# A change to a kernel

A Trainium2 kernel in raw Bass. Each change is traced through the code before it is run; then its result is given, and at the end why.

## The inputs

From the reference program:

~~~python
kernel_name = 'mk_flamingo_gated_d4_seqx_r4_de1ee5'
~~~

The reference program's inputs, by name, type and shape:

~~~text
x: float32 [8, 256, 256]
ctx_1024: float32 [8, 256, 256]
mask_Bx1xSxS2_ik1: int32 [8, 1, 256, 256]
g_xattn: float32 [4]
g_ffn: float32 [4]
L0_ffn_routing_token: float32 [256]
L0_ffn_light_gamma: float32 [256]
L0_ffn_light_w1: float32 [256, 128]
L0_ffn_light_b1: float32 [128]
L0_ffn_light_w2: float32 [128, 256]
L0_ffn_light_b2: float32 [256]
L0_ffn_heavy_gamma: float32 [256]
L0_ffn_heavy_w1: float32 [256, 1024]
L0_ffn_heavy_b1: float32 [1024]
L0_ffn_heavy_w2: float32 [1024, 256]
L0_ffn_heavy_b2: float32 [256]
L1_xattn_Wq: float32 [256, 256]
L1_xattn_bq: float32 [256]
L1_xattn_Wk: float32 [256, 256]
L1_xattn_bk: float32 [256]
L1_xattn_Wv: float32 [256, 256]
L1_xattn_bv: float32 [256]
L1_xattn_Wo: float32 [256, 256]
L1_xattn_bo: float32 [256]
L1_ffn_Wr: float32 [256, 8]
L1_ffn_W1: float32 [8, 256, 1024]
L1_ffn_b1: float32 [8, 1024]
L1_ffn_W2: float32 [8, 1024, 256]
L1_ffn_b2: float32 [8, 256]
L2_xattn_W_q: float32 [256, 256]
L2_xattn_W_k: float32 [256, 256]
L2_xattn_W_v: float32 [256, 256]
L2_xattn_W_o: float32 [256, 256]
L2_xattn_b_o: float32 [256]
L2_ffn_norm_weight: float32 [256]
L2_ffn_gate_w: float32 [8, 256]
L2_ffn_w1: float32 [8, 512, 256]
L2_ffn_b1: float32 [8, 512]
L2_ffn_w2: float32 [8, 256, 512]
L2_ffn_b2: float32 [8, 256]
L3_xattn_Wq: float32 [256, 256]
L3_xattn_bq: float32 [256]
L3_xattn_Wkv: float32 [256, 512]
L3_xattn_bkv: float32 [512]
L3_xattn_Wo: float32 [256, 256]
L3_xattn_bo: float32 [256]
L3_ffn_w1: float32 [1024, 256]
L3_ffn_conv_w: float32 [1024, 1, 3]
L3_ffn_conv_b: float32 [1024]
L3_ffn_w2: float32 [256, 1024]
~~~

## The kernel

This version passes the check below. Parts that the changes do not touch are left out, as marked.

~~~python
from contextlib import ExitStack
import numpy as np
import concourse.bass as bass
from concourse import mybir
F32 = mybir.dt.float32
F32R = mybir.dt.float32r
BF16 = mybir.dt.bfloat16
I32 = mybir.dt.int32
U32 = mybir.dt.uint32
ALU = mybir.AluOpType
ACT = mybir.ActivationFunctionType
AX = mybir.AxisListType
ds = bass.ds
P = 128
B, S, D = 8, 256, 256
HEADS, DH = 16, 16
T = B * S
TILES = T // P
KC = D // P
GROUPS = T // 512
PAIRS = HEADS // 2
STEPS = B * PAIRS
QUADS = STEPS // 2
LAYERS = 4
# ... lines 25 to 31 left out
KEY, TIMES_V, BACK = 3, 4, 5
# ... lines 33 to 35 left out
NJ = {0: 9, 1: 8, 2: 4}
# ... lines 37 to 40 left out
FED = {0: T // P, 1: 2 * T // P, 2: 2 * T // P, 3: T // P}
# ... lines 42 to 67 left out
def build(nc, io, upto=8):
    ctx = ExitStack()
    with ctx:
# ... lines 71 to 210 left out
        def biases(l, e):
            return bb[:, place(e) * BIAS:place(e) * BIAS + D + NJ[l] * P]
# ... lines 213 to 217 left out
        PS = ctx.enter_context(nc.psum_tensor("PS", [P, 8, 512], F32))
# ... lines 219 to 222 left out
        padded = sem("padded")
# ... lines 224 to 233 left out
        mt_done, row_in = sem("mt_done"), sem("row_in", 4)
        nat_mm, max_done = sem("nat_mm"), sem("max_done")
        maxT_mm = sem("maxT_mm")
        sc_mm, exp_done = sem("sc_mm"), sem("exp_done")
        pv_mm, pv_done = sem("pv_mm"), sem("pv_done")
# ... lines 239 to 248 left out
        y_mm, y_done = {0: sem("y0_mm"), 3: sem("y3_mm")}, sem("y_done", LAYERS)
# ... lines 250 to 264 left out
        ffn = lambda l: 2 * l + 1 < upto
        def ln_ready(l, u):
# ... lines 267 to 270 left out
            return y_done[l - 1], FED[l - 1]
# ... lines 272 to 284 left out
        def fed(l):
            return (yo_done, NT * l) if l in (1, 2) else (y_done[l], FED[l])
# ... lines 287 to 294 left out
        def _(sp):
# ... lines 296 to 315 left out
            def load_ternary():
                sp.wait_ge(y_done[2], 24)
# ... lines 318 to 326 left out
            for l in lo_l:
# ... lines 328 to 364 left out
                if l == 0:
                    sp.wait_ge(v_done, GROUPS)
                    sp.dma_start(wslots[:, 0:KC * NJ[0] * P].rearrange("p (c h) -> p c h", c=KC),
                                 io["W1_0"].rearrange("(c p) h -> p c h", p=P)).then_inc(w0_in, 16)
                    sp.wait_ge(sc_mm, 2 * PAIRS)
                    sp.dma_start(wslots[:, KC * NJ[0] * P:W0].rearrange("p (j d) -> p j d", d=D),
                                 io["W2_0"].rearrange("(j p) d -> p j d", p=P)).then_inc(w0_in, 16)
                if not ffn(l):
# ... lines 373 to 385 left out
                    n0 = NT * (l - 1)
                    def load_tile(i, p):
                        sp.wait_ge(xg_mm, n0 + i - AHEAD + 1 if i < AHEAD + 2 else n0 + i - 1)
                        sp.dma_start(xg[:, p], home(i)).then_inc(xg_in[p], 16)
                    def store_tile(i, p):
                        sp.wait_ge(yo_done, n0 + i + 1)
                        sp.dma_start(ys[P * i:P * (i + 1), :], yo[:, p]).then_inc(ys_out[p], 16)
                    for i in range(AHEAD - 3):
                        store_tile(i, i % 2)
                    for i in range(AHEAD, NT):
                        if i in LATE:
                            n = LATE.index(i)
                            sp.wait_ge(late_in[n], 16 * (LATE[n + 1] - i) * l)
                        load_tile(i, i % 2)
                        if 0 <= i - 2 * AHEAD - 2 < GROUPS:
                            load_ctx(i - 2 * AHEAD - 2)
                        store_tile(i - 3, (i - 3) % 2)
                    load_proj(l + 1)
                    for i in range(NT - 3, NT):
                        store_tile(i, i % 2)
            if upto == 8:
                for g in range(GROUPS):
                    sp.wait_ge(y_done[3], 4 * (g + 1))
                    sp.dma_start(io["out"].rearrange("(t p) d -> p t d", p=P)[:, 4 * g:4 * g + 4, :],
                                 x_res[:, 4 * g:4 * g + 4, :]).then_inc(out_done, 16)
                sp.wait_ge(out_done, 16 * GROUPS)
            else:
                if upto % 2:
                    sp.wait_ge(xo_done[upto // 2], OUT[upto // 2])
                else:
                    sp.wait_ge(*ln_ready(upto // 2, upto))
                sp.dma_start(io["out"].rearrange("(t p) d -> p t d", p=P), x_res[:]).then_inc(out_done, 16)
                sp.wait_ge(out_done, 16)
        @block.gpsimd
        def _(pool):
            nc.gpsimd.memset(zero[:], 0.0).then_inc(padded, 1)
            def pad_v():
                nc.gpsimd.memset(v_heads(0, TILES)[:, :, :, DH:DH + 1], 1.0).then_inc(padded, 1)
                nc.gpsimd.memset(vpad[:, :, HEADS * (DH + 1):], 0.0).then_inc(padded, 1)
            pad_v()
            def load_expert(l, e):
                slot, h = e % 2, NJ[l] * P
                nc.gpsimd.dma_start(w_raw(e)[:, 0:KC * h].rearrange("p (c h) -> p c h", c=KC),
                                    io[f"W1_{l}"][e * D:(e + 1) * D, :].rearrange("(c p) h -> p c h", p=P)
                                    ).then_inc(w_in[slot], 16)
                nc.gpsimd.dma_start(w_raw(e)[:, KC * h:2 * KC * h].rearrange("p (j d) -> p j d", d=D),
                                    io[f"W2_{l}"][e * h:(e + 1) * h, :].rearrange("(j p) d -> p j d", p=P)
                                    ).then_inc(w_in[slot], 16)
            def load_stack(l, b, at):
                of, h = (1, 0)[at // 2], at % 2
                if at == 0 and b >= SLOTS:
                    pool.wait_ge(sc_mm, 2 * STEPS * l + 2 * PAIRS * (b - SLOTS + 1))
                if at == 0 and b == SLOTS - 1:
                    for g in range(GROUPS):
                        pool.wait_ge(*stored(k_out, l, g))
                if at == 0 and b < SLOTS:
                    nc.gpsimd.dma_start(stack[MAXROW:MAXROW + 65:64, b % SLOTS, 1].rearrange("p c n -> p (c n)"),
                                        io["ones_rows"]).then_inc(stack_in[b % SLOTS], 16)
                pool.wait_ge(*stored((q_out, k_out)[of], l, b // 2))
                rows = lambda r, n: stack[64 * h + DH * r:64 * h + DH * (r + n), b % SLOTS, of]
                part = parts[of, h][:, :, b * S:(b + 1) * S]
                first, both = (0, 1) if of else (2, 0)
                nc.gpsimd.dma_start(rows(first, 1), part[0:DH]).then_inc(stack_in[b % SLOTS], 16)
                nc.gpsimd.dma_start(rows(both, 2), part).then_inc(stack_in[b % SLOTS], 16)
            def scale_bo(l):
                pool.wait_ge(wproj_in, PROJ_IN[l])
                pool.wait_ge(gates, 1)
                nc.gpsimd.tensor_scalar(bob[:], bob[:], tg[:, l:l + 1], None, ALU.mult).then_inc(bias_scaled, 1)
            def add_bo(l, b):
                if b == 0:
                    pool.wait_ge(bias_scaled, 2 + l)
                    pool.wait_ge(xn_ready, GROUPS * (2 * l + 1))
                x = x_res[:, 2 * b:2 * b + 2, :]
                nc.gpsimd.tensor_tensor(x, x, bob[:].unsqueeze(1).broadcast_to([P, 2, D]), ALU.add).then_inc(bias_added, 1)
            def put_rows(l, n):
                j, c, b = QUADS * l + n, 2 * n % PAIRS, 2 * n // PAIRS
                pool.wait_ge(mt_done, j + 1)
                nc.gpsimd.dma_start(stack[MAXROW:MAXROW + 65:64, b % SLOTS, 0, c:c + 2, :].rearrange("p c n -> p (c n)"),
                                    mt[:, j % 4, :]).then_inc(row_in[j % 4], 16)
            for l in lo_l:
                if l:
                    pool.wait_ge(*fed(l - 1))
                    pad_v()
                if l in (1, 2) and ffn(l):
                    if l == 1:
                        pool.wait_ge(y_mm[0], GROUPS * NJ[0])
                        pool.wait_ge(sc_mm, 2 * STEPS)
                    else:
                        pool.wait_ge(y_done[1], FED[1])
                    for e in range(2):
                        load_expert(l, e)
                if l == 0:
                    def make_mask(b):
                        pool.wait_ge(mask_in[b % 2], 32 * (b // 2 + 1))
                        nc.gpsimd.tensor_scalar(mask_b[:, b], stage_i[:, b % 2], 0.0, MASKED, ALU.is_equal, ALU.mult
                                                ).then_inc(mask_done, 1)
                    for g in range(GROUPS):
                        pool.wait_ge(khi_done, g + 1)
                        if g >= 2:
                            pool.wait_ge(*stored(k_out, 0, g - 2))
                        nc.gpsimd.tensor_tensor(k_lo(g), ctx_at(g), k_hi(g).bitcast(F32), ALU.subtract
                                                ).then_inc(klo_done, 1)
                        if g == 0:
                            make_mask(0)
                        if g == 2:
                            for at in range(4):
                                load_stack(0, 0, at)
                    make_mask(1)
                    pool.wait_ge(v0_in, 16)
                    for g in range(GROUPS):
                        nc.gpsimd.tensor_copy(v_heads(4 * g, 4)[:, :, :, 0:DH],
                                              v_in[:, 4 * g:4 * g + 4, :].rearrange("p t (h d) -> p t h d", d=DH)
                                              ).then_inc(v_done, 1)
                else:
                    for at in range(4):
                        load_stack(l, 0, at)
                for at in range(3):
                    load_stack(l, 1, at)
                for n in range(QUADS):
                    if l == 0 and n % 2 == 1 and n // 2 + 2 < B:
                        make_mask(n // 2 + 2)
                    put_rows(l, n)
                    if l and n == 3:
                        scale_bo(l)
                    if l and 4 <= n < 4 + B:
                        add_bo(l, n - 4)
                    if (n + 7) // 4 < B:
                        load_stack(l, (n + 7) // 4, (n + 3) % 4)
                if l == 3 and ffn(3):
                    pool.wait_ge(o_done, QUADS * 4)
                    for j, c in enumerate(CONV_PE):
                        for tap in range(3):
                            nc.gpsimd.tensor_scalar(diag(j, tap), ident[:], col("conv_w", tap * NJ3 + c), None, ALU.mult
                                                    ).then_inc(diag_done, 1)
                if l == 0 and ffn(0):
                    pool.wait_ge(w0_in, 32)
                    w1 = wslots[:, 0:KC * NJ[0] * P].rearrange("p (c h) -> p c h", c=KC)
                    for c in range(KC):
                        nc.gpsimd.tensor_scalar(w1[:, c, 0:P], w1[:, c, 0:P], col("gamma_l", c), None, ALU.mult
                                                ).then_inc(w0_scaled, 1)
                        nc.gpsimd.tensor_scalar(w1[:, c, P:], w1[:, c, P:], col("gamma_h", c), None, ALU.mult
                                                ).then_inc(w0_scaled, 1)
                    for w in range(2):
                        pool.wait_ge(w0h_done, w + 1)
                        at = slice(w * W0 // 2, (w + 1) * W0 // 2)
                        nc.gpsimd.tensor_tensor(w0l[:, at], wslots[:, at], w0h[:, at].bitcast(F32), ALU.subtract
                                                ).then_inc(w0l_done, 1)
                    pool.wait_ge(later_in, 64)
                    nc.gpsimd.tensor_tensor(b2b[:, 0, :], b2b[:, 0, :], b2b[:, 1, :], ALU.add).then_inc(bias_scaled, 1)
                    pool.wait_ge(bias_scaled, 1)
                    nc.gpsimd.tensor_scalar(b2b[:, 0, :], b2b[:, 0, :], tg[:, 4:5], None, ALU.mult).then_inc(bias_scaled, 1)
                    pool.wait_ge(bias_scaled, 2)
                    pool.wait_ge(xn_ready, 2 * GROUPS)
                    for g in range(GROUPS):
                        x = x_res[:, 4 * g:4 * g + 4, :]
                        nc.gpsimd.tensor_tensor(x, x, b2b[:, 0, :].unsqueeze(1).broadcast_to([P, 4, D]), ALU.add
                                                ).then_inc(bias_added, 1)
                if l in (1, 2) and ffn(l):
                    n = 2 * KC * NJ[l] * P
                    def load_biases(e):
                        nc.gpsimd.dma_start(biases(l, e), io[f"b_{l}"][e * P:(e + 1) * P, :]).then_inc(bias_in, 16)
                    def split(e):
                        slot = e % 2
                        w, wh, wl = w_raw(e)[:, 0:n], w_hi(e)[:, 0:n], w_lo(e)[:, 0:n]
                        pool.wait_ge(w_in[slot], 32 * (EXPERTS // 2 * (l - 1) + e // 2 + 1))
                        nc.gpsimd.tensor_tensor(wh, w, zero[:].broadcast_to([P, n]), ALU.add).then_inc(split_hi, 1)
                        pool.wait_ge(split_hi, SPLITS * (l - 1) + 2 * CUTS + e - 1)
                        pool.wait_ge(bias_in, 16 * (EXPERTS * (l - 1) + e + 1))
                        nc.gpsimd.tensor_tensor(wl, w, wh.bitcast(F32), ALU.subtract).then_inc(split_done, 1)
                    def fetch(e):
                        if e == 2:
                            pool.wait_ge(split_done, EXPERTS * (l - 1) + 2)
                        else:
                            pool.wait_ge(tiles_done, pool.value_load(upto_e[0:1, e - 3:e - 2], min_val=1, max_val=2 * NT + 2))
                            nc.gpsimd.tensor_tensor(gone[:, 0:1], zero[:], zero[:], ALU.add)
                        load_expert(l, e)
                        if e > 2:
                            load_biases(e)
                    def gather(i, into):
                        return nc.gpsimd.indirect_dma_start(into, None, xt, bass.IndirectOffsetOnAxis(idx[:, i:i + 1], 0))
                    def gather_late(n):
                        for i in range(LATE[n], LATE[n + 1]):
                            gather(i, home(i)).then_inc(late_in[n], 16)
                    pool.wait_ge(xo_done[l], B)
                    for e in range(2):
                        load_biases(e)
                    pool.wait_ge(xt_out, 16 * GROUPS * l)
                    pool.wait_ge(idx_done, 2 * l - 1)
                    for i in range(AHEAD):
                        gather(i, tile_in(i, i % 2)).then_inc(xq_in[i if i < 2 else 1 + i // 2], 16)
                    pool.wait_ge(idx_done, 2 * l)
                    gather_late(0)
                    pool.wait_ge(tables, l)
                    pool.wait_ge(bias_in, 16 * (EXPERTS * (l - 1) + 2))
                    load_biases(2)
                    fetch(2)
                    for e in range(2, EXPERTS):
                        if e > 2:
                            fetch(e)
                        if e == 3:
                            gather_late(2)
                        split(e)
                        if e == 2:
                            gather_late(1)
                    pool.wait_ge(split_done, EXPERTS * l)
                    pool.wait_ge(placed, l)
                    for p in range(2):
                        pool.wait_ge(ys_out[p], 16 * ((NT + 1 - p) // 2) * l)
                    for k in range(FED[l]):
                        if k >= 8:
                            pool.wait_ge(y_done[l], added(k - 8))
# ... lines 597 to 600 left out
        def _(pe):
# ... lines 602 to 639 left out
                    transposes(2 * l, g + 1)
                at = q_bank(l, g)
                if at == 4:
                    pe.wait_ge(v_done, GROUPS * (l + 1))
                if g:
                    same = [n for n in range(g) if q_bank(l, n) == at]
                    if same:
                        pe.wait_ge(qlo_done, GROUPS * l + same[-1] + 1)
                for oc in range(KC):
                    for kc in range(KC):
                        mm = pe.matmul(PS[:, at + oc, :], wproj[:, 0, kc, oc * P:(oc + 1) * P],
                                       xnT[:, kc, ds(g * 512, 512)], start=(kc == 0), stop=(kc == KC - 1))
                mm.then_inc(q_mm, 1)
            def project(l):
                if l == 0:
                    for g in range(GROUPS):
                        transposes(0, g)
                    pe.wait_ge(consts, 3)
                    return
                if l == 1:
                    for g in range(GROUPS):
                        if g == GROUPS - 1:
                            transposes(2, 0)
                        keys_values(l, g)
                    for g in range(GROUPS):
                        queries(l, g)
                else:
                    u = 2 * l
                    keys_values(l, 0)
                    keys_values(l, 1)
                    keys_values(l, 2)
                    transposes(u, 0)
                    keys_values(l, 3)
                    queries(l, 0)
                    transposes(u, 1)
                    transposes(u, 2)
                    queries(l, 1)
                    queries(l, 2)
                    transposes(u, 3)
                    queries(l, 3)
            def attend(l):
                for n in range(QUADS + BACK):
                    k = n - KEY
                    for m in range(2):
                        if n < QUADS:
                            scores_nat(l, 2 * n + m)
                        if 0 <= k < QUADS:
                            scores_key(l, 2 * k + m)
                        if l == 0:
                            if 0 <= k < QUADS:
                                mask_key(2 * k + m)
                        if m == 0:
                            if 1 <= n <= QUADS:
                                max_rows(l, n - 1)
                            if n >= BACK:
                                back(l, n - BACK)
                        elif 0 <= n - TIMES_V < QUADS:
                            times_v(l, n - TIMES_V)
            def scores_nat(l, t):
                s, b, c = STEPS * l + t, t // PAIRS, t % PAIRS
                if t == 0:
                    pe.wait_ge(qlo_done, GROUPS * (l + 1))
                    pe.wait_ge(klo_done, GROUPS * (l + 1))
                    if l:
                        pe.wait_ge(v_done, GROUPS * (l + 1))
                if c == 0:
                    loads = sum(x % SLOTS == b % SLOTS for x in range(B)) * l + b // SLOTS + 1
                    pe.wait_ge(stack_in[b % SLOTS], 128 * loads + 16 * (l + 1))
                if s:
                    pe.wait_ge(max_done, 2 * s - 1)
                q, kk = stack[:, b % SLOTS, 0, c], stack[:, b % SLOTS, 1, c]
                for qt in range(2):
                    for h in range(2):
                        rows = slice(64 * h, 64 * h + MAXROW)
                        mm = pe.matmul(PS[:, (2 * t + h) % 3, qt * S:(qt + 1) * S], q[rows, qt * P:(qt + 1) * P],
                                       kk[rows], start=True, stop=True)
                        if qt:
                            mm.then_inc(nat_mm, 1)
            def max_rows(l, n):
                j = QUADS * l + n
                pe.wait_ge(max_done, 4 * j + 4)
                if j:
                    pe.wait_ge(mt_done, j)
                issued = QUADS * l + max(n + 1 - TIMES_V, 0)
                if issued:
                    pe.wait_ge(pv_done, issued)
                pe.transpose(PS[:, 6, S:S + P], nm[:, j % 2, :], ident[:]).then_inc(maxT_mm, 1)
            def scores_key(l, t):
                s, b, c = STEPS * l + t, t // PAIRS, t % PAIRS
                j = s // 2
                pe.wait_ge(row_in[j % 4], 16 * (j // 4 + 1))
                if s:
                    pe.wait_ge(exp_done, 2 * s - 1)
                q, kk = stack[:, b % SLOTS, 0, c], stack[:, b % SLOTS, 1, c]
                for kt in range(2):
                    for h in range(2):
                        rows = slice(64 * h, 64 * h + STACK)
                        mm = pe.matmul(PS[:, 3 + (2 * t + h) % 3, kt * S:(kt + 1) * S], kk[rows, kt * P:(kt + 1) * P],
                                       q[rows], start=(l > 0 or kt == 0), stop=(l > 0), skip_group_check=(l == 0))
                        if l and kt:
                            mm.then_inc(sc_mm, 1)
            def mask_key(t):
                if t % PAIRS == 0:
                    pe.wait_ge(mask_done, t // PAIRS + 1)
                for h in range(2):
                    pe.matmul(PS[:, 3 + (2 * t + h) % 3, :], bar[:], mask_b[:, t // PAIRS, 1], start=False,
                              stop=True, skip_group_check=True).then_inc(sc_mm, 1)
            def times_v(l, n):
                j, b = QUADS * l + n, 2 * n // PAIRS
                pe.wait_ge(exp_done, 4 * j + 4)
                if n == 0:
                    pe.wait_ge(v_done, GROUPS * (l + 1))
                    pe.wait_ge(padded, 2 * (l + 1) + 1)
                if j:
                    pe.wait_ge(pv_done, j)
                pe.wait_ge(mt_done, QUADS * l + min(n + TIMES_V, QUADS))
                for kt in range(2):
                    for strip in range(4):
                        t, h = 2 * n + strip // 2, strip % 2
                        head = 2 * (t % PAIRS) + h
                        mm = pe.matmul(PS[32 * strip:32 * strip + 32, 6, 0:S],
                                       vpad[:, 2 * b + kt, (DH + 1) * head:(DH + 1) * head + 32],
                                       probs_at(t, h)[:, kt * S:(kt + 1) * S],
                                       start=(kt == 0), stop=(kt == 1))
                mm.then_inc(pv_mm, 1)
            def back(l, n):
                j = QUADS * l + n
                pe.wait_ge(pv_done, j + 1)
                if j:
                    pe.wait_ge(o_done, j)
                for qt in range(2):
                    mm = pe.transpose(PS[:, 7, qt * P:(qt + 1) * P], pvs[:, j % 2, qt * P:(qt + 1) * P], ident[:])
                mm.then_inc(oT_mm, 1)
            def out_transposes(l, b):
                b0, p = B * (l - 1) + b, b % 2
                pe.wait_ge(o_done, QUADS * l + QUADS // B * (b + 1))
                if b >= 2:
                    pe.wait_ge(oTr_done, b0 - 1)
                for kc in range(KC):
                    for qt in range(2):
                        mm = pe.transpose(PS[:, p, kc * 256 + qt * P:kc * 256 + (qt + 1) * P],
                                          onat[:, 2 * b + qt, kc * P:(kc + 1) * P], ident[:])
                mm.then_inc(oTr_mm, 1)
            def out_project(l, b):
                b0, p = B * (l - 1) + b, b % 2
                pe.wait_ge(oTr_done, b0 + 1)
                if b >= 2:
                    pe.wait_ge(xo_done[l], b - 1)
                for qt in range(2):
                    o = PS[:, 2 + p, qt * D:(qt + 1) * D]
                    for kc in range(KC):
                        mm = pe.matmul(o, oTs[:, p, kc * 256 + qt * P:kc * 256 + (qt + 1) * P], wproj[:, 3, kc, :],
                                       start=(kc == 0), stop=(kc == KC - 1))
                mm.then_inc(wo_mm, 1)
            def router(l, g):
                if g == 0:
                    pe.wait_ge(wg_in, 16 * l)
                else:
                    pe.wait_ge(lg_done, GROUPS * (l - 1) + g)
                    to_tokens(l, g - 1)
                for kc in range(KC):
                    mm = pe.matmul(PS[0:8, 7, :], wg[:, kc, :], xnT[:, kc, ds(g * 512, 512)],
                                   start=(kc == 0), stop=(kc == KC - 1))
                mm.then_inc(lg_mm, 1)
            def to_tokens(l, g):
                pe.wait_ge(lg_done, GROUPS * (l - 1) + g + 1)
                if g == 3:
                    pe.wait_ge(route_v[l], 1)
                for t in range(4):
                    mm = pe.transpose(PS[:, 4 + g % 3, 8 * t:8 * t + 8], lgT[:, t * P:(t + 1) * P], ident[0:8, 0:8])
                mm.then_inc(lgn_mm, 1)
            w0 = lambda w: (w[:, 0:KC * NJ[0] * P].rearrange("p (c h) -> p c h", c=KC),
                            w[:, KC * NJ[0] * P:].rearrange("p (j d) -> p j d", d=D))
            def hidden(n, j):
                q = NJ[0] * n + j
                if j == 0:
                    pe.wait_ge(x0l_done, n + 1)
                if q >= 4:
                    pe.wait_ge(h_done[0], q - 3)
                (wh, _), (wl, _) = w0(w0h), w0(w0l)
                at, cut = slice(n * 512, (n + 1) * 512), slice(j * P, (j + 1) * P)
                o = PS[:, 4 + q % 4, :]
                for c in range(KC):
                    pe.matmul(o, wh[:, c, cut], x0h[:, c, at], start=(c == 0), stop=False)
                    pe.matmul(o, wh[:, c, cut], x0l[:, c, at], start=False, stop=False)
                    mm = pe.matmul(o, wl[:, c, cut], x0h[:, c, at], start=False, stop=(c == KC - 1))
                mm.then_inc(h_mm[0], 1)
            def outputs(n, j):
                nj, p = NJ[0], n % 2
                q = nj * n + j
                if q == 0:
                    pe.wait_ge(w0l_done, 2)
                    pe.wait_ge(x0l_done, GROUPS)
                pe.wait_ge(h0l_done, q + 1)
                if j == 0 and n >= 2:
                    pe.wait_ge(y_done[0], 4 * n - 4)
                (_, wh), (_, wl) = w0(w0h), w0(w0l)
                for t in range(4):
                    o = PS[:, 2 * p + t // 2, (t % 2) * D:(t % 2 + 1) * D]
# ... lines 839 to 843 left out
                mm.then_inc(y_mm[0], 1)
            def feed():
                todo = [(n, j) for n in range(GROUPS) for j in range(NJ[0])]
# ... lines 847 to 853 left out
            def sparse(l):
                nj = NJ[l]
                nh = nj // 4
                n0, h0 = NT * (l - 1), NT * (NJ[1] // 4) * (l - 1)
# ... lines 858 to 947 left out
            def quantised():
# ... lines 949 to 974 left out
                def output(g):
                    for h in range(2):
                        pe.wait_ge(n2_done, 2 * g + h + 1)
                        if g:
                            pe.wait_ge(y_done[3], 4 * g - 2 + 2 * h)
# ... lines 980 to 983 left out
                        mm.then_inc(y_mm[3], 1)
# ... lines 985 to 1008 left out
            for l in lo_l:
# ... lines 1010 to 1012 left out
                if l:
                    out_transposes(l, 0)
                    for b in range(B):
                        if b + 1 < B:
                            out_transposes(l, b + 1)
                        if b == 0 and l == 3:
                            pe.wait_ge(o_done, QUADS * (l + 1))
# ... lines 1020 to 1022 left out
                if not ffn(l):
# ... lines 1024 to 1055 left out
        def _(act):
# ... lines 1057 to 1155 left out
            def exps(l, t):
                s = STEPS * l + t
                j = s // 2
                for h in range(2):
                    act.wait_ge(sc_mm, 2 * s + h + 1)
# ... lines 1161 to 1164 left out
            def take_rows(l, n):
                j = QUADS * l + n
# ... lines 1167 to 1169 left out
                nc.scalar.activation(mt[:, j % 4, :], PS[0:8, 6, S:S + P], ACT.Identity).then_inc(mt_done, 1)
            def take_pv(l, n):
                j = QUADS * l + n
# ... lines 1173 to 1175 left out
                nc.scalar.activation(pvs[:, j % 2, :], PS[:, 6, 0:S], ACT.Identity).then_inc(pv_done, 1)
            def attend(l):
                for n in range(QUADS + TIMES_V):
                    k = n - KEY
                    if 0 <= k < QUADS:
                        exps(l, 2 * k)
                    if 1 <= n <= QUADS:
                        take_rows(l, n - 1)
                    if 0 <= k < QUADS:
                        exps(l, 2 * k + 1)
                    if n >= TIMES_V:
                        take_pv(l, n - TIMES_V)
# ... lines 1188 to 1197 left out
            def split_high(l, e, q):
                n, slot = 2 * KC * NJ[l] * P // CUTS, e % 2
# ... lines 1200 to 1223 left out
            def feed():
                nj = NJ[0]
                for q in range(GROUPS * nj):
# ... lines 1227 to 1232 left out
                    if q >= 3:
                        act.wait_ge(y_mm[0], q - 2)
                    nc.scalar.activation(h0h[:, q % 3, :], h0f[:, q % 2, :], ACT.Identity).then_inc(h0h_done, 1)
            def sparse(l):
                nh = NJ[l] // 4
                n0, h0 = NT * (l - 1), NT * (NJ[1] // 4) * (l - 1)
# ... lines 1239 to 1283 left out
            def quantised():
# ... lines 1285 to 1303 left out
                def integers(g):
                    for h in range(2):
                        act.wait_ge(q3_p, Q3P * g + 11 + h)
                        if g:
                            act.wait_ge(y_mm[3], 2 * g - 1 + h)
# ... lines 1309 to 1327 left out
            for l in lo_l:
                project(l)
                attend(l)
                if l:
                    for b in range(B):
                        take_oT(l, b)
                        if l in (1, 2) and ffn(l):
# ... lines 1335 to 1337 left out
                if not ffn(l):
                    continue
                u = 2 * l + 1
                if l == 0:
                    act.wait_ge(w0_scaled, 4)
                    act.wait_ge(w0_in, 32)
                    act.wait_ge(o_done, QUADS)
# ... lines 1345 to 1389 left out
        def _(dve):
# ... lines 1391 to 1579 left out
            def maximum(l, t, h):
                s = STEPS * l + t
# ... lines 1582 to 1601 left out
            def reciprocals(l, n):
                j = QUADS * l + n
                dve.wait_ge(oT_mm, j + 1)
                nc.vector.reciprocal(rc[:, j % 2], oT(n)[:, :, :, DH]).then_inc(rc_done, 1)
            def divide(l, n):
                j, b = QUADS * l + n, 2 * n // PAIRS
# ... lines 1608 to 1612 left out
            def attend(l):
                for n in range(QUADS + BACK):
                    if n < QUADS:
# ... lines 1616 to 1619 left out
                    if n < QUADS:
# ... lines 1621 to 1623 left out
                    if n < QUADS:
# ... lines 1625 to 1631 left out
            def add_out(l, more):
                for b in range(B):
# ... lines 1634 to 1640 left out
                    halved = l in (1, 2) and ffn(l)
# ... lines 1642 to 1657 left out
            def split_low(l, e, q):
                n = 2 * KC * NJ[l] * P // CUTS
# ... lines 1660 to 1688 left out
            def add_out0(b):
                dve.wait_ge(o_done, QUADS // B * b + QUADS // B)
# ... lines 1691 to 1824 left out
            def sparse(l):
                nh = NJ[l] // 4
                n0, h0 = NT * (l - 1), NT * (NJ[1] // 4) * (l - 1)
# ... lines 1828 to 1874 left out
                for t in range(0, TILES, 2):
                    for n in range(4):
                        at, k = t + n % 2, 2 * (t + n % 2) + n // 2
                        dve.wait_ge(yg_in[k % 8], 16 * (FED[l] // 8 * (l - 1) + k // 8 + 1))
                        if n >= 2:
                            dve.wait_ge(y_done[l], 2 * t + n - 1)
                        nc.vector.scalar_tensor_tensor(x_res[:, at, :], yg[:, k, :], gt[:, 6 + n // 2, at:at + 1], x_res[:, at, :],
                                                       ALU.mult, ALU.add).then_inc(y_done[l], 1)
                    if t % 4:
# ... lines 1884 to 1886 left out
                        dve.wait_ge(y_done[l], 2 * t + 4)
# ... lines 1888 to 1896 left out
                if l == 2 and ffn(3):
# ... lines 1898 to 1900 left out
            def feed():
                for n in range(GROUPS):
                    for j in range(NJ[0]):
                        q = NJ[0] * n + j
# ... lines 1905 to 1914 left out
            def feed_stats(n):
                dve.wait_ge(y_done[0], 4 * n + 4)
                for t in range(4):
                    stats(2, 4 * n + t)
            def add_feed(n):
                dve.wait_ge(y_mm[0], NJ[0] * (n + 1))
                dve.wait_ge(bias_added, n + 1)
                for t in range(4):
                    x = x_res[:, 4 * n + t, :]
                    nc.vector.scalar_tensor_tensor(x, PS[:, 2 * (n % 2) + t // 2, (t % 2) * D:(t % 2 + 1) * D], tg[:, 4:5], x,
                                                   ALU.mult, ALU.add).then_inc(y_done[0], 1)
            def quantised():
# ... lines 1927 to 1959 left out
                def add(g):
                    for t in range(4):
                        x = x_res[:, 4 * g + t, :]
                        if t % 2 == 0:
                            dve.wait_ge(y_mm[3], 2 * g + t // 2 + 1)
                        nc.vector.scalar_tensor_tensor(x, PS[:, t // 2, (t % 2) * D:(t % 2 + 1) * D], q3g[:, g % 2, 1, t:t + 1],
                                                       x, ALU.mult, ALU.add).then_inc(y_done[3], 1)
# ... lines 1967 to 2005 left out
            for l in lo_l:
# ... lines 2007 to 2011 left out
                else:
                    add_out(l, ternary() if l == 3 and ffn(3) else [])
                if not ffn(l):
# ... lines 2015 to 2100 left out
~~~

## The check

Each version is built for the chip and then run in the instruction-level simulator with its race detector on. The run must end, and the outputs must be finite and agree with the reference within bounds. A version can fail by a data race, a semaphore race, a deadlock, NaN or inf, wrong values, a read of memory that it has not written, or a refusal by the build. The simulator fills memory that was never written with NaN and refuses most reads of bytes that still belong to an earlier tile. The race detector takes semaphore waits and drains, with what follows from them, as order. Queue order serves between TensorE's matmuls and transposes, except in the row-tile case below; on another engine it does not order a compute instruction's write after an earlier compute instruction's read, whatever the distance. It also counts as data races, when nothing orders them, two engines on one PSUM bank and 32-partition quadrant, reads included; two matmuls from different row tiles of one tiling mode into one bank and quadrant; and two Pool instructions in which different Q7 cores both read or both write the same 16 partitions, the cores being counted from each operand's start partition. A wait on an engine's compute instruction covers its earlier compute instructions. Most reads of SBUF or PSUM bytes last written under another tensor's name are refused, padding included.

## Change 1, to the kernel above

~~~diff
--- before.py
+++ after.py
@@ -720,9 +720,6 @@
                 pe.wait_ge(max_done, 4 * j + 4)
                 if j:
                     pe.wait_ge(mt_done, j)
-                issued = QUADS * l + max(n + 1 - TIMES_V, 0)
-                if issued:
-                    pe.wait_ge(pv_done, issued)
                 pe.transpose(PS[:, 6, S:S + P], nm[:, j % 2, :], ident[:]).then_inc(maxT_mm, 1)
             def scores_key(l, t):
                 s, b, c = STEPS * l + t, t // PAIRS, t % PAIRS
@@ -752,7 +749,6 @@
                     pe.wait_ge(padded, 2 * (l + 1) + 1)
                 if j:
                     pe.wait_ge(pv_done, j)
-                pe.wait_ge(mt_done, QUADS * l + min(n + TIMES_V, QUADS))
                 for kt in range(2):
                     for strip in range(4):
                         t, h = 2 * n + strip // 2, strip % 2
~~~

### Trace

1. The diff, in order.
   - Hunk 1, `max_rows`: drops `issued` and `pe.wait_ge(pv_done, issued)` before the transpose into `PS[:, 6, S:S + P]` (bank 6, columns 256 to 383, all partitions).
   - Hunk 2, `times_v`: drops `pe.wait_ge(mt_done, QUADS * l + min(n + TIMES_V, QUADS))` before matmuls into `PS[32 * strip:..., 6, 0:S]` (bank 6, columns 0 to 255, four quadrants).
   - No shape, allocation or increment changes.

2. Users of bank 6 during attention. TensorE writes it in `max_rows` and `times_v`. ScalarE reads it in `take_rows` (`PS[0:8, 6, S:S + P]`, then `mt_done`) and in `take_pv` (`PS[:, 6, 0:S]`, then `pv_done`). Columns are disjoint, but the Trainium skill's PSUM page states that a TensorE write and a ScalarE read of one bank and 32-partition quadrant collide even at different columns.

3. Orders per trip, with KEY, TIMES_V, BACK = 3, 4, 5, B = 8, PAIRS = 8, QUADS = 32.
   - TensorE trip n: nat(2n), key(2n-6), `mask_key` in layer 0, `max_rows(n-1)`, `back(n-5)`, nat(2n+1), key(2n-5), `mask_key` again in layer 0, `times_v(n-4)`.
   - ScalarE trip n: exps(2n-6), `take_rows(n-1)`, exps(2n-5), `take_pv(n-4)`.

4. Trips 0 to 3, layer 0: no `times_v` has been issued, so bank 6 holds only transposes. `max_rows(1)` waits `mt_done` 1, `max_rows(2)` waits 2. Each transpose waits for the previous row copy, so these trips close on `if j: pe.wait_ge(mt_done, j)`.

5. Trip 4, hunk 2. `max_rows(3)` writes bank 6; `take_rows(3)` reads quadrant 0 and brings `mt_done` to 4. Then `times_v(0)` writes strip 0, also quadrant 0. The removed wait was `mt_done` >= min(0 + 4, 32) = 4. Does another wait cover that read?
   - `times_v(0)` waits `exp_done` >= 4: exps(0) and exps(1), issued in ScalarE trip 3.
   - key(3), just before, waits `exp_done` >= 2*3-1 = 5: the first head of exps(2), issued in ScalarE trip 4 ahead of `take_rows(3)`.
   - key(2) and key(3) wait `row_in[1]` >= 16, fed by `put_rows(1)` after `mt_done` 2.
   - nat(9) waits `max_done` >= 17, a VectorE maximum over natural scores; that needs `nat_mm`, not ScalarE's copy of row 3.
   - `v_done`, `padded` and `mask_done` concern other producers.
   The highest ScalarE point reached is exp 5, before `take_rows(3)`. Nothing printed orders the read ahead of strip 0's write.

6. Trip 5, hunk 1. `times_v(0)` was issued in trip 4; `take_pv(0)` reads all four quadrants in ScalarE trip 4, after exps(3). `max_rows(4)` then transposes into all quadrants. Formerly issued = 4+1-4 = 1. Remaining:
   - `mt_done` >= 4 gives `take_rows(3)`, before `take_pv(0)`.
   - key(4) waits `exp_done` >= 7, the first head of exps(3), still before `take_pv(0)`.
   - `max_done` >= 20 needs nat(9), issued before `times_v(0)`.
   - `back(0)` waits `pv_done` 1 but is issued after `max_rows(4)`.
   The read of PV quad 0 is unordered with that transpose.

7. A middle trip, 20: `max_rows(19)` has `mt_done` 19 and `exp_done` 67 behind it. Exps(33) contributes counts 67 and 68, and `take_pv(15)` follows it. The earlier `back(14)` gives only `pv_done` 15; the removed wait was 16. Same gap.

8. Tail: in trip 32 `max_rows(31)` is the last transpose, and `times_v(28)` formerly waited `mt_done` 32. In trip 33 `times_v(29)` waits `pv_done` 29, meaning `take_pv(28)`, which ScalarE issues after `take_rows(31)`; a wait on it covers the earlier read. That trip is ordered, the ones before are not.

9. Could the hidden VectorE lines close it? VectorE's waits for maximum(9) could name `pv_done` or `mt_done` only in left-out lines. The printed `reciprocals` waits only on `oT_mm`; for quad 0 that comes from `back(0)`, later than `max_rows(4)`. No printed line shows a chain.

10. Other effects. TensorE writes stay in queue order, and no transpose falls between the kt=0 and kt=1 groups of one `times_v`, so written bits are kept. Removing waits adds no cycle. Semaphore increments and their remaining waits keep their order.

11. Forecast: the pair met first is ScalarE `take_rows(3)` against TensorE `times_v(0)` in bank 6, quadrant 0; `take_pv(0)` against `max_rows(4)` follows. Both lack order, and a PSUM bank conflict should be reported as a data race.

Verdict before the run: it fails with a data race (chance of passing: 3 in 100).

### Result

The version failed with a data race.

~~~text
PsumBankConflict: PSUM bank conflict (core 0): PE WRITE(PS) and the earlier Activation READ(PS) both use PSUM bank 6, partitions 0-31, and nothing orders them: the earlier instruction is Activation instruction #31 and engine PE is only synchronized with Activation instructions through #29.
Prior Instruction I-21949 : ACT Activation wait:S[maxT_mm]>=4 out=[dt.float32r@mt_set+384:[[512, 8], [1, 128]]] in=[dt.float32@PS_set+3328:[[4096, 8], [1, 128]], 0, 1, 0] func=ActivationFunctionType.Identity  update:S[mt_done]++1
Current Instruction I-2225 :  PE Matmult wait:S[padded]>=3 out=[dt.float32@PS_set+3072:[[4096, 32], [1, 256]]] in=[dt.float32@probs_set:[[2048, 128], [1, 256]], dt.float32@vpad_set:[[4608, 128], [1, 32]]] start_tensor_calc=True stop_tensor_calc=False tile_size=(128, 32) tile_position=(0, 0) 
~~~

## Why change 1 failed

Another version passed the same check. Against the failing version:

~~~diff
--- before.py
+++ after.py
@@ -466,14 +466,6 @@
                 if l:
                     pool.wait_ge(*fed(l - 1))
                     pad_v()
-                if l in (1, 2) and ffn(l):
-                    if l == 1:
-                        pool.wait_ge(y_mm[0], GROUPS * NJ[0])
-                        pool.wait_ge(sc_mm, 2 * STEPS)
-                    else:
-                        pool.wait_ge(y_done[1], FED[1])
-                    for e in range(2):
-                        load_expert(l, e)
                 if l == 0:
                     def make_mask(b):
                         pool.wait_ge(mask_in[b % 2], 32 * (b // 2 + 1))
@@ -507,6 +499,14 @@
                     put_rows(l, n)
                     if l and n == 3:
                         scale_bo(l)
+                    if l in (1, 2) and ffn(l) and n == 6:
+                        if l == 1:
+                            pool.wait_ge(y_mm[0], GROUPS * NJ[0])
+                            pool.wait_ge(sc_mm, 2 * STEPS)
+                        else:
+                            pool.wait_ge(y_done[1], FED[1])
+                        for e in range(2):
+                            load_expert(l, e)
                     if l and 4 <= n < 4 + B:
                         add_bo(l, n - 4)
                     if (n + 7) // 4 < B:
@@ -720,6 +720,9 @@
                 pe.wait_ge(max_done, 4 * j + 4)
                 if j:
                     pe.wait_ge(mt_done, j)
+                issued = QUADS * l + max(n + 1 - TIMES_V, 0)
+                if issued:
+                    pe.wait_ge(pv_done, issued)
                 pe.transpose(PS[:, 6, S:S + P], nm[:, j % 2, :], ident[:]).then_inc(maxT_mm, 1)
             def scores_key(l, t):
                 s, b, c = STEPS * l + t, t // PAIRS, t % PAIRS
@@ -749,6 +752,7 @@
                     pe.wait_ge(padded, 2 * (l + 1) + 1)
                 if j:
                     pe.wait_ge(pv_done, j)
+                pe.wait_ge(mt_done, QUADS * l + min(n + TIMES_V, QUADS))
                 for kt in range(2):
                     for strip in range(4):
                         t, h = 2 * n + strip // 2, strip % 2
~~~

The message names `take_rows(0, 3)`: the output at `mt_set+384` is slot 3, and the instruction waits for `maxT_mm` >= 4. It reads `PS[0:8, 6, S:S + P]`. The other party is the first strip of `times_v(0, 0)`, a start matmul at tile position (0, 0) that waits for `padded` >= 3 and writes bank 6, columns 0 to 255.

ScalarE trip 4 issues both heads of `exps(2)`, then `take_rows(3)`. Before `times_v(0)`, TensorE's furthest exponential wait is in `scores_key(3)`: `exp_done` >= 2*3-1 = 5, the first head of `exps(2)`. That fits "only synchronized with Activation instructions through #29", with the read at #31. The deleted `pe.wait_ge(mt_done, QUADS * l + min(n + TIMES_V, QUADS))` asked for 4, which is this copy.

The deciding rule is in the message and in the Trainium skill's PSUM page: two engines on one bank and 32-partition quadrant conflict, even at disjoint columns. Restoring the `mt_done` wait truly orders the pair. The restored `pv_done` wait orders the opposite pair, a `take_pv` read against the next transpose. A chip could be harmed: where the accesses overlap, that page reports `PSUM_COLLISION`, status 1004 and mostly wrong data for the reader. How often they would overlap here was not run.

The trace in hindsight. Step 5 decided it: `exp_done` >= 5 is the furthest ScalarE point reached, two instructions before the copy, which matches #29 against #31. The message settles step 9's doubt for this pair: whatever the left-out VectorE lines wait on, no chain reached `take_rows(3)`. Step 5's remark about the VectorE maximum also rested on left-out lines. The second fault, `take_pv(0)` against `max_rows(4)`, was not reported, since the run stopped at the earlier conflict. Its recount holds: `mt_done` 4 and `exp_done` 7 both precede that read, and the removed wait asked for `pv_done` 1. It stays likely but not run; the passing version restores that wait and lacks the fault.

To carry over. When a wait is removed between TensorE writes and ScalarE reads of one PSUM bank, list every reader of that bank and quadrant, other columns included, and find the furthest instruction of the reader's queue that the remaining waits cover.
